# A change to a kernel

A Trainium2 kernel in raw Bass. Each change is traced through the code before it is run; then its result is given, and at the end why.

## The inputs

From the reference program:

~~~python
kernel_name = 'mk_dlrm_tower_d1_rec_r8_2349a2'
~~~

The reference program's inputs, by name, type and shape:

~~~text
r_dense_features: float32 [512, 128]
ids: int32 [512, 26]
tbl_0: float32 [125000, 128]
tbl_1: float32 [12500, 128]
tbl_2: float32 [1250, 128]
tbl_3: float32 [1250, 128]
tbl_4: float32 [12500, 128]
tbl_5: float32 [1000, 128]
tbl_6: float32 [1000, 128]
tbl_7: float32 [1000, 128]
tbl_8: float32 [1250, 128]
tbl_9: float32 [12500, 128]
tbl_10: float32 [12500, 128]
tbl_11: float32 [1250, 128]
tbl_12: float32 [12500, 128]
tbl_13: float32 [12500, 128]
tbl_14: float32 [1250, 128]
tbl_15: float32 [12500, 128]
tbl_16: float32 [1000, 128]
tbl_17: float32 [1250, 128]
tbl_18: float32 [12500, 128]
tbl_19: float32 [1000, 128]
tbl_20: float32 [1250, 128]
tbl_21: float32 [1250, 128]
tbl_22: float32 [1250, 128]
tbl_23: float32 [1250, 128]
tbl_24: float32 [1000, 128]
tbl_25: float32 [1250, 128]
W_top1: float32 [607, 512]
b_top1: float32 [512]
W_top2: float32 [512, 256]
b_top2: float32 [256]
W_top3: float32 [256, 1]
~~~

## The kernel

This version passes the check below.

~~~python
from contextlib import ExitStack
import concourse.bass as bass
from concourse import mybir
F32 = mybir.dt.float32
F32R = mybir.dt.float32r
I32 = mybir.dt.int32
ALU = mybir.AluOpType
ACT = mybir.ActivationFunctionType
P = 128
BATCH, D, FIELDS = 512, 128, 26
H1, H2 = 512, 256
TILES = BATCH // P
SLOTS = FIELDS + 1
PITCH = 32
QUADS = P // PITCH
OC1, OC2 = H1 // P, H2 // P
TABLE_ROWS = [125000, 12500, 1250, 1250, 12500, 1000, 1000, 1000, 1250, 12500, 12500, 1250, 12500,
              12500, 1250, 12500, 1000, 1250, 12500, 1000, 1250, 1250, 1250, 1250, 1000, 1250]
HOT = [5, 6, 7, 16, 19, 24, 2]
NHOT = len(HOT)
KP = 125
KP_A = 112
KTS = [TABLE_ROWS[f] // KP for f in HOT]
KT_MAX = max(KTS)
STEP_COUNTS = sorted(set(KTS))
ROW_ID_AT = [sum(n for n in STEP_COUNTS if n < kt) for kt in KTS]
KS_ACT = [[4, 5, 6] if 0 < i < NHOT - 1 else [4, 5] for i in range(NHOT)]
RUNS_DVE = [[(0, 2), (2, 4)] + [(k, min(k + 2, KTS[i])) for k in range(max(KS_ACT[i]) + 1, KTS[i], 2)]
            for i in range(NHOT)]
STEP_AT = [sum(KTS[:i]) for i in range(NHOT)]
HOT_STEPS, PART_STEPS, TABLE_RING = 24, 20, 3
EARLY = 1 + NHOT
DIRECT = 2
SLOT_TABLES = HOT + [f for f in range(FIELDS) if f not in HOT]
COLD = SLOT_TABLES[NHOT:]
COLD_AT = [sum(TABLE_ROWS[f] for f in COLD[:k]) for k in range(len(COLD))]
MAIN = 16
EXTRA_WIDTHS = [w for w in (4, 2, 1) if (len(COLD) - MAIN) & w]
EXTRA_AT = [MAIN + sum(EXTRA_WIDTHS[:n]) for n in range(len(EXTRA_WIDTHS))]
GATHERS = [(EXTRA_AT[n], w, p) for n, w in enumerate(EXTRA_WIDTHS) for p in range(0, P, P // w)]
GATHERS += [(0, MAIN, p) for p in range(0, P, P // MAIN)]
NG, NX = len(GATHERS), len(COLD) - MAIN
assert NX <= 4 and NG == len(COLD)
BATCHES = [(0, NX), (NX, NX + 4), (NX + 4, NX + 8), (NX + 8, NX + 12), (NX + 12, NX + 14), (NX + 14, NX + 16)]
NB = len(BATCHES)
USES = NB // 2
ROW_SETS = 2
PARTS, BANKS, PER_BANK, BANK = 4, 2, 4, 512
PER_PART = BANKS * PER_BANK
COLS = QUADS * SLOTS
CHUNKS = PARTS + 1
STEPS = 3
STRIPS = SLOTS // STEPS
STRIP_ROWS = [2, 5, 8, 11, 14, 18, 20, 24, 26]
STRIP_AT = [sum(STRIP_ROWS[:q]) for q in range(STRIPS)]
assert sum(STRIP_ROWS) == P and all(n >= STEPS * q + STEPS - 1 for q, n in enumerate(STRIP_ROWS))
def build(nc, ins, out):
    with ExitStack() as ctx:
        def sb(name, shape, dt=F32):
            return ctx.enter_context(nc.sbuf_tensor(name, shape, dt))
        def ps(name, shape):
            return ctx.enter_context(nc.psum_tensor(name, shape, F32))
        def sem(name):
            return ctx.enter_context(nc.semaphore(name))
        cold_ids = sb("cold_ids_sb", [P, TILES + 1, NG], I32)
        cold_rows = sb("cold_rows", [P, TILES, NG], I32)
        dense = sb("dense", [P, TILES, D])
        ident = sb("ident", [P, P])
        rows = sb("rows", [P, ROW_SETS, NG, D])
        dense_t = sb("dense_t", [P, TILES, P])
        early = sb("early", [P, EARLY, (TILES - DIRECT) * P])
        vecs = sb("vecs", [P, 2, P, PITCH])
        dots = sb("dots", [P, TILES, PARTS, STEPS, PITCH])
        w1_dense = sb("w1_dense", [P, 2, H1])
        w1_fold = sb("w1_fold", [P, H1])
        w1_dots = sb("w1_dots", [P, STEPS, H1])
        w2 = sb("w2", [P, OC1, H2])
        w3 = sb("w3", [P, OC2])
        b1 = sb("b1", [P, OC1])
        b2 = sb("b2", [P, OC2])
        h1 = sb("h1", [P, OC1, P])
        h2 = sb("h2", [P, OC2, P])
        y = sb("y", [P, TILES])
        hot_ids = sb("hot_ids", [NHOT, BATCH], I32)
        hot_ids_r = sb("hot_ids_r", [NHOT, BATCH], F32R)
        ones_row = sb("ones_row", [NHOT, NHOT, P], F32R)
        table = sb("table", [P, TABLE_RING, KT_MAX, D])
        table_hi = sb("table_hi", [P, PART_STEPS, D], F32R)
        table_lo = sb("table_lo", [P, PART_STEPS, D], F32R)
        row_id = sb("row_id", [P, sum(STEP_COUNTS)])
        minus_row_id = sb("minus_row_id", [P, sum(STEP_COUNTS)])
        distance = sb("distance", [P, max(len(ks) for ks in KS_ACT), BATCH])
        one_hot = sb("one_hot", [P, HOT_STEPS, BATCH], F32R)
        sums_even = sb("sums_even", [SLOTS, STRIPS * PARTS * STEPS * PITCH])
        sums = [x.rearrange("a (q h j g s) -> a q h j g s", q=STRIPS, h=PARTS, j=STEPS, s=QUADS)
                for x in (sums_even[:, :],
                          table[0:SLOTS].rearrange("a r k d -> a (r k d)")[:, 0:STRIPS * PARTS * STEPS * PITCH])]
        ps_dve = ps("ps_dve", [P, 4, P])
        ps_act = ps("ps_act", [P, 4, P])
        ps_gram = ps("ps_gram", [P, 2 * BANKS, BANK])
        ps_h_bank = ps("ps_h_bank", [P, 2, BANK])
        ps_h_dve = ps_h_bank[:, 0, 0:H1 // 2].rearrange("h (o p) -> h o p", p=P)
        ps_h_act = ps_h_bank[:, 1, 0:H1 // 2].rearrange("h (o p) -> h o p", p=P)
        ps_h2_dve = ps_h_bank[:, 0, H1 // 2:H1 // 2 + P]
        ps_h2_act = ps_h_bank[:, 1, H1 // 2:H1 // 2 + P]
        ps_y = ps_h_bank[:, 0, H1 // 2 + P:H1 // 2 + P + 1]
        ps_pick = ps_gram[:, 2:4, :]
        ps_ids_dve = ps_gram[:, 0:2, :]
        ps_ids_act = ps_h_bank
        s_ids = sem("s_ids")
        s_cold_rows = sem("s_cold_rows")
        s_dense = sem("s_dense")
        s_hot_ids = sem("s_hot_ids")
        s_table = [sem(f"s_table{i}") for i in range(NHOT)]
        s_w1_dense = sem("s_w1_dense")
        s_w = sem("s_w")
        s_small = sem("s_small")
        s_zero = sem("s_zero")
        s_ident = sem("s_ident")
        s_row_id = sem("s_row_id")
        s_minus = sem("s_minus")
        s_pad = sem("s_pad")
        s_w1_fold = sem("s_w1_fold")
        s_ones_row = sem("s_ones_row")
        s_hot_ids_r = sem("s_hot_ids_r")
        s_ps_ids = sem("s_ps_ids")
        s_distance = sem("s_distance")
        s_hi = sem("s_hi")
        s_lo = sem("s_lo")
        s_hot_dve = sem("s_hot_dve")
        s_hot_act = sem("s_hot_act")
        s_picked = sem("s_picked")
        s_pick_read = sem("s_pick_read")
        s_rows = [[sem(f"s_rows{r}_{g}") for g in range(NB)] for r in range(ROW_SETS)]
        s_dense_tp = sem("s_dense_tp")
        s_dense_read = sem("s_dense_read")
        s_tp = sem("s_tp")
        s_dve_read = sem("s_dve_read")
        s_act_read = sem("s_act_read")
        s_early = sem("s_early")
        s_gram = sem("s_gram")
        s_sums_dve = sem("s_sums_dve")
        s_sums_act = sem("s_sums_act")
        s_dots = [sem(f"s_dots{t}") for t in range(TILES)]
        s_dots_pool = sem("s_dots_pool")
        s_h1_dve = sem("s_h1_dve")
        s_h1_act = sem("s_h1_act")
        s_h2_dve = sem("s_h2_dve")
        s_h2_act = sem("s_h2_act")
        s_y = sem("s_y")
        s_h_dve_read = sem("s_h_dve_read")
        s_h_act_read = sem("s_h_act_read")
        s_h2_dve_read = sem("s_h2_dve_read")
        s_h2_act_read = sem("s_h2_act_read")
        s_y_read = sem("s_y_read")
        s_out = sem("s_out")
        def steps_made(steps, i, n=0):
            return sum(len(x) for x in steps[:i]) + n
        def picked_before(step, ring):
            return 0 if step < ring else 1 + max(i for i in range(NHOT) if STEP_AT[i] <= step - ring)
        def chunks_to(t, part, half=1):
            return t * CHUNKS + part + (half if part == PARTS - 1 else 0) + 1
        def uses_to(t, g):
            return t * USES + g // 2 + 1
        def evictions(t, g):
            n0, n1 = BATCHES[g]
            bank = ps_dve if g % 2 == 0 else ps_act
            first = [n for n in range(n0, n1) if n == n0 or GATHERS[n][0] != GATHERS[n - 1][0]]
            for a, b in zip(first, first[1:] + [n1]):
                slot, w, p0 = GATHERS[a]
                yield (vecs[:, t % 2, p0:p0 + (b - a) * (P // w), EARLY + slot:EARLY + slot + w],
                       bank[:, a - n0:b - n0, :].rearrange("d n (p f) -> d (n p) f", f=w))
        def own_sums(t, part, s, half=None):
            g0, n = (0, PER_PART) if half is None else (half * PER_BANK, PER_BANK)
            b0 = part % 2 * BANKS + (half or 0)
            src = ps_gram[PITCH * s:PITCH * s + SLOTS, b0:b0 + n // PER_BANK, :].rearrange(
                "a k (g c) -> a (k g) c", g=PER_BANK)[:, :, SLOTS * s:SLOTS * (s + 1)]
            return (sums[t % 2][:, :, part, :, g0:g0 + n, s], src.rearrange("a g (q j) -> a q j g", q=STRIPS))
        def strip(t, q):
            n = STRIP_ROWS[q]
            return (dots[STRIP_AT[q]:STRIP_AT[q] + n, t].rearrange("p h j m -> p (h j m)"),
                    sums[t % 2][0:n, q].rearrange("a h j g s -> a (h j g s)"))
        block = ctx.enter_context(nc.Block())
        @block.sync
        def _(sp):
            def load_table(i):
                whole = ins[f"tbl_{HOT[i]}"].rearrange("(p k) d -> p k d", k=KTS[i])
                if i >= TABLE_RING:
                    sp.wait_ge(s_lo, i - TABLE_RING + 1)
                sp.dma_start(table[0:KP_A, i % TABLE_RING, 0:KTS[i]], whole[0:KP_A]).then_inc(s_table[i], 16)
                sp.dma_start(table[KP_A:KP, i % TABLE_RING, 0:KTS[i]], whole[KP_A:KP]).then_inc(s_table[i], 16)
            def move_strips(t, strips):
                sp.wait_ge(s_sums_dve, chunks_to(t, PARTS - 1))
                sp.wait_ge(s_sums_act, chunks_to(t, PARTS - 1))
                for q in strips:
                    dst, src = strip(t, q)
                    sp.dma_start(dst, src).then_inc(s_dots[t], 16)
            sp.dma_start(cold_ids[:, :, :], ins["cold_ids"]).then_inc(s_ids, 16)
            sp.dma_start(hot_ids[:, :], ins["hot_ids"]).then_inc(s_hot_ids, 16)
            load_table(0)
            sp.dma_start(dense[:, :, :], ins["r_dense_features"].rearrange("(p t) d -> p t d", t=TILES)
                         ).then_inc(s_dense, 16)
            load_table(1)
            for i in range(2, NHOT):
                sp.wait_ge(s_hi, i - 1)
                load_table(i)
            sp.wait_ge(s_hi, NHOT - 1)
            sp.dma_start(w1_dense[:, :, :], ins["w1_dense"]).then_inc(s_w1_dense, 16)
            sp.dma_start(b1[:, :], ins["b_top1"]).then_inc(s_small, 16)
            sp.dma_start(b2[:, :], ins["b_top2"]).then_inc(s_small, 16)
            sp.dma_start(w3[:, :], ins["W_top3"]).then_inc(s_small, 16)
            sp.dma_start(w1_dots[:, :, :], ins["w1_dots"]).then_inc(s_w, 16)
            sp.dma_start(w2[:, :, :], ins["W_top2"]).then_inc(s_w, 16)
            move_strips(0, range(STRIPS))
            move_strips(1, range(STRIPS))
            move_strips(2, range(STRIPS))
            move_strips(3, range(0, STRIPS, 3))
            sp.wait_ge(s_y_read, TILES)
            sp.dma_start(out.rearrange("(p t) o -> p (t o)", t=TILES), y[:, :]).then_inc(s_out, 16)
            sp.wait_ge(s_out, 16)
        @block.gpsimd
        def _(pool):
            nc.gpsimd.memset(ident[:, :], 0.0).then_inc(s_zero, 1)
            for n in STEP_COUNTS:
                at = ROW_ID_AT[KTS.index(n)]
                nc.gpsimd.iota(row_id[:, at:at + n], [[1, n]], base=0, channel_multiplier=n,
                               allow_small_or_imprecise_dtypes=True).then_inc(s_row_id, 1)
            pool.wait_ge(s_zero, 1)
            nc.gpsimd.affine_select(out=ident[:, :], in_=ident[:, :], compare_op=ALU.not_equal, fill=1.0,
                                    base=0, pattern=[[-1, P]], channel_multiplier=1).then_inc(s_ident, 1)
            pool.wait_ge(s_cold_rows, 1)
            for t in range(TILES):
                for g, (n0, n1) in enumerate(BATCHES):
                    if t >= ROW_SETS:
                        pool.wait_ge(s_tp, (t - ROW_SETS) * NB + g + 1)
                    for n in range(n0, n1):
                        pool.indirect_dma_start(
                            out=rows[:, t % ROW_SETS, n, :], out_offset=None, in_=ins["cold"],
                            in_offset=bass.IndirectOffsetOnAxis(ap=cold_rows[:, t, n:n + 1], axis=0),
                        ).then_inc(s_rows[t % ROW_SETS][g], 16)
            t = TILES - 1
            pool.wait_ge(s_sums_dve, chunks_to(t, PARTS - 1))
            pool.wait_ge(s_sums_act, chunks_to(t, PARTS - 1))
            for q in range(2, STRIPS, 3):
                dst, src = strip(t, q)
                pool.dma_start(dst, src).then_inc(s_dots_pool, 16)
        @block.tensor
        def _(pe):
            def spread_ids(i):
                if i >= 2:
                    pe.wait_ge(s_hot_dve, steps_made(RUNS_DVE, i - 1))
                    pe.wait_ge(s_distance, steps_made(KS_ACT, i - 1))
                for bank in (ps_ids_dve, ps_ids_act):
                    last = pe.matmul(bank[:, i % 2, :], ones_row[:, i, :], hot_ids_r[:, :], start=True, stop=True)
                last.then_inc(s_ps_ids, 1)
            def pick(i):
                pe.wait_ge(s_hi, i + 1)
                if i >= 2:
                    pe.wait_ge(s_pick_read, i - 1)
                def products(k, part):
                    return pe.matmul(ps_pick[:, i % 2, :], part[0:KP, (STEP_AT[i] + k) % PART_STEPS, :],
                                     one_hot[0:KP, (STEP_AT[i] + k) % HOT_STEPS, :],
                                     start=(part is table_hi and k == 0), stop=(part is table_lo and k == KTS[i] - 1))
                for k in range(KTS[i]):
                    if k == 4 and i + 2 < NHOT:
                        spread_ids(i + 2)
                    if k in KS_ACT[i]:
                        pe.wait_ge(s_hot_act, steps_made(KS_ACT, i, KS_ACT[i].index(k) + 1))
                    for n, (k0, _) in enumerate(RUNS_DVE[i]):
                        if k == k0:
                            pe.wait_ge(s_hot_dve, steps_made(RUNS_DVE, i, n + 1))
                    products(k, table_hi)
                    if k == 1:
                        pe.wait_ge(s_lo, i + 1)
                        products(0, table_lo)
                    if k >= 1:
                        last = products(k, table_lo)
                last.then_inc(s_picked, 1)
            def transposes(t, g):
                n0, n1 = BATCHES[g]
                pe.wait_ge(s_rows[t % ROW_SETS][g], (t // ROW_SETS + 1) * 16 * (n1 - n0))
                if g % 2 == 0:
                    bank = ps_dve
                    if (t, g) == (0, 0):
                        pe.wait_ge(s_dense_read, 1)
                    else:
                        pe.wait_ge(s_dve_read, uses_to(t, g) - 1)
                else:
                    bank = ps_act
                    if (t, g) != (0, 1):
                        pe.wait_ge(s_act_read, uses_to(t, g) - 1)
                for n in range(n0, n1):
                    last = pe.transpose(bank[:, n - n0, :], rows[:, t % ROW_SETS, n, :], ident[:, :])
                last.then_inc(s_tp, 1)
            def gram(t, part, half=None):
                if part == 0:
                    if t < DIRECT:
                        pe.wait_ge(s_pick_read, NHOT)
                    else:
                        pe.wait_ge(s_early, t - DIRECT + 1)
                    pe.wait_ge(s_dve_read, uses_to(t, 0))
                g = 1 + part + (half or 0)
                pe.wait_ge(s_dve_read if g % 2 == 0 else s_act_read, uses_to(t, g))
                n = t * PARTS + part - 2
                if n >= 0 and not half:
                    pe.wait_ge(s_sums_dve, chunks_to(n // PARTS, n % PARTS))
                    pe.wait_ge(s_sums_act, chunks_to(n // PARTS, n % PARTS))
                for g in range(PER_PART) if half is None else range(half * PER_BANK, (half + 1) * PER_BANK):
                    p0 = QUADS * (part * PER_PART + g)
                    c0 = g % PER_BANK * P
                    last = pe.matmul(ps_gram[:, part % 2 * BANKS + g // PER_BANK, c0:c0 + COLS],
                                     vecs[:, t % 2, p0:p0 + QUADS, :], vecs[:, t % 2, p0:p0 + QUADS, 0:SLOTS],
                                     start=True, stop=True)
                last.then_inc(s_gram, 1)
            def layer_1_dense(t):
                if t == 0:
                    pe.wait_ge(s_w1_fold, 1)
                else:
                    pe.wait_ge(s_h2_act_read, t)
                    pe.wait_ge(s_y_read, t)
                for bank, o0 in ((ps_h_act, OC1 // 2), (ps_h_dve, 0)):
                    for o in range(OC1 // 2):
                        pe.matmul(bank[:, o, :], w1_fold[:, (o0 + o) * P:(o0 + o + 1) * P], dense_t[:, t, :],
                                  start=(o == 0), stop=False, skip_group_check=True)
            def layer_1(t):
                if t == 0:
                    pe.wait_ge(s_w, 32)
                if t < TILES - 1:
                    pe.wait_ge(s_dots[t], 16 * STRIPS)
                else:
                    pe.wait_ge(s_dots[t], 16 * (STRIPS - STRIPS // 3))
                    pe.wait_ge(s_dots_pool, 16 * (STRIPS // 3))
                for bank, o0, s_done in ((ps_h_act, OC1 // 2, s_h1_act), (ps_h_dve, 0, s_h1_dve)):
                    for o in range(OC1 // 2):
                        for j in range(STEPS):
                            last = pe.matmul(bank[:, o, :], w1_dots[:, j, (o0 + o) * P:(o0 + o + 1) * P],
                                             dots[:, t, :, j, :],
                                             start=False, stop=(j == STEPS - 1), skip_group_check=True)
                    last.then_inc(s_done, 1)
            def layer_2(t):
                pe.wait_ge(s_h_act_read, t * 2 + 2)
                for c in (2, 3):
                    pe.matmul(ps_h2_act, w2[:, c, P:2 * P], h1[:, c, :], start=(c == 2), stop=False)
                pe.wait_ge(s_h_dve_read, t * 2 + 2)
                for c in (2, 3, 0, 1):
                    last = pe.matmul(ps_h2_dve, w2[:, c, 0:P], h1[:, c, :], start=(c == 2), stop=(c == 1))
                last.then_inc(s_h2_dve, 1)
                for c in (0, 1):
                    last = pe.matmul(ps_h2_act, w2[:, c, P:2 * P], h1[:, c, :], start=False, stop=(c == 1))
                last.then_inc(s_h2_act, 1)
            def layer_3(t):
                if t == 0:
                    pe.wait_ge(s_small, 48)
                pe.wait_ge(s_h2_dve_read, t + 1)
                pe.wait_ge(s_h2_act_read, t + 1)
                for c in range(OC2):
                    last = pe.matmul(ps_y, h2[:, c, :], w3[:, c:c + 1], start=(c == 0), stop=(c == OC2 - 1))
                last.then_inc(s_y, 1)
            pe.wait_ge(s_ones_row, 1)
            pe.wait_ge(s_hot_ids_r, 1)
            spread_ids(0)
            spread_ids(1)
            pe.wait_ge(s_ident, 1)
            pe.wait_ge(s_dense, 16)
            for t in range(TILES):
                last = pe.transpose(ps_dve[:, t, :], dense[:, t, :], ident[:, :])
            last.then_inc(s_dense_tp, 1)
            pick(0)
            pick(1)
            transposes(0, 0)
            pick(2)
            transposes(0, 1)
            pick(3)
            transposes(0, 2)
            pick(4)
            transposes(0, 3)
            pick(5)
            transposes(0, 4)
            transposes(0, 5)
            pick(6)
            transposes(1, 0)
            pe.wait_ge(s_pad, 2)
            pe.wait_ge(s_dense_read, 2)
            gram(0, 0)
            transposes(1, 1)
            gram(0, 1)
            transposes(1, 2)
            gram(0, 2)
            gram(0, 3, 0)
            gram(0, 3, 1)
            transposes(1, 3)
            gram(1, 0)
            transposes(1, 4)
            gram(1, 1)
            transposes(1, 5)
            gram(1, 2)
            gram(1, 3, 0)
            gram(1, 3, 1)
            layer_1_dense(0)
            transposes(2, 0)
            layer_1(0)
            transposes(2, 1)
            layer_2(0)
            gram(2, 0)
            layer_3(0)
            transposes(2, 2)
            layer_1_dense(1)
            gram(2, 1)
            transposes(2, 3)
            layer_1(1)
            gram(2, 2)
            layer_2(1)
            transposes(2, 4)
            gram(2, 3, 0)
            layer_3(1)
            transposes(2, 5)
            gram(2, 3, 1)
            layer_1_dense(2)
            transposes(3, 0)
            transposes(3, 1)
            gram(3, 0)
            layer_1(2)
            transposes(3, 2)
            layer_2(2)
            gram(3, 1)
            layer_3(2)
            layer_1_dense(3)
            transposes(3, 3)
            gram(3, 2)
            transposes(3, 4)
            gram(3, 3, 0)
            transposes(3, 5)
            gram(3, 3, 1)
            layer_1(3)
            layer_2(3)
            layer_3(3)
        @block.vector
        def _(dve):
            dve.wait_ge(s_ident, 1)
            nc.vector.tensor_copy(ones_row[:, :, :], ident[0:NHOT, 0:NHOT].unsqueeze(2).to_broadcast([NHOT, NHOT, P])
                                  ).then_inc(s_ones_row, 1)
            nc.vector.memset(vecs[:, 0, :, SLOTS:PITCH], 0.0).then_inc(s_pad, 1)
            dve.wait_ge(s_ids, 16)
            nc.vector.tensor_tensor(cold_rows[:, :, :], cold_ids[:, 0:TILES, :],
                                    cold_ids[:, TILES:TILES + 1, :].to_broadcast([P, TILES, NG]), ALU.add
                                    ).then_inc(s_cold_rows, 1)
            nc.vector.memset(vecs[:, 1, :, SLOTS:PITCH], 0.0).then_inc(s_pad, 1)
            dve.wait_ge(s_row_id, len(STEP_COUNTS))
            def read_transposed(t, g):
                dve.wait_ge(s_tp, t * NB + g + 1)
                for dst, src in evictions(t, g):
                    last = nc.vector.tensor_copy(dst, src)
                last.then_inc(s_dve_read, 1)
            def one_hots(i, n):
                k0, k1 = RUNS_DVE[i][n]
                at, shape = ROW_ID_AT[i], [KP, k1 - k0, BATCH]
                if n == 0:
                    dve.wait_ge(s_ps_ids, i + 1)
                before = picked_before(STEP_AT[i] + k1 - 1, HOT_STEPS)
                if before >= 1:
                    dve.wait_ge(s_picked, before)
                m = (STEP_AT[i] + k0) % HOT_STEPS
                nc.vector.tensor_tensor(
                    one_hot[0:KP, m:m + k1 - k0, :], ps_ids_dve[0:KP, i % 2, :].unsqueeze(1).to_broadcast(shape),
                    row_id[0:KP, at + k0:at + k1].unsqueeze(2).to_broadcast(shape), ALU.is_equal
                    ).then_inc(s_hot_dve, 1)
            def low_part(i):
                dve.wait_ge(s_hi, i + 1)
                for k0, k1, m in part_runs(i):
                    last = nc.vector.tensor_sub(table_lo[0:KP, m:m + k1 - k0], table[0:KP, i % TABLE_RING, k0:k1],
                                                table_hi[0:KP, m:m + k1 - k0].bitcast(F32))
                last.then_inc(s_lo, 1)
            for i in range(NHOT):
                one_hots(i, 0)
                low_part(i)
                if i == 2:
                    dve.wait_ge(s_dense_tp, 1)
                    nc.vector.tensor_copy(dense_t[:, :, :], ps_dve[:, :, :]).then_inc(s_dense_read, 1)
                if i == 3:
                    read_transposed(0, 0)
                if i == 5:
                    read_transposed(0, 2)
                for n in range(1, len(RUNS_DVE[i])):
                    one_hots(i, n)
                if i == 2:
                    dve.wait_ge(s_dense_read, 1)
                    nc.vector.tensor_copy(vecs[:, :, :, 0], dense_t[:, 0:DIRECT, :])
                    nc.vector.tensor_copy(early[:, 0, :].rearrange("d (t p) -> d t p", p=P), dense_t[:, DIRECT:TILES, :]
                                          ).then_inc(s_dense_read, 1)
            read_transposed(0, 4)
            read_transposed(1, 0)
            def read_sums(t, part, half=None):
                dve.wait_ge(s_gram, chunks_to(t, part, 1 if half is None else half))
                if part == 0 and t >= 2:
                    dve.wait_ge(s_dots[t - 2], 16 * STRIPS)
                for s in (0, 1):
                    last = nc.vector.tensor_copy(*own_sums(t, part, s, half))
                last.then_inc(s_sums_dve, 1)
            def relu_1(t):
                if t == 0:
                    dve.wait_ge(s_small, 48)
                dve.wait_ge(s_h1_dve, t + 1)
                for o in range(OC1 // 2):
                    nc.vector.tensor_scalar(h1[:, o, :], ps_h_dve[:, o, :], b1[:, o:o + 1], 0.0,
                                            ALU.add, ALU.max).then_inc(s_h_dve_read, 1)
            def relu_2(t):
                dve.wait_ge(s_h2_dve, t + 1)
                nc.vector.tensor_scalar(h2[:, 0, :], ps_h2_dve, b2[:, 0:1], 0.0,
                                        ALU.add, ALU.max).then_inc(s_h2_dve_read, 1)
            def read_y(t):
                dve.wait_ge(s_y, t + 1)
                nc.vector.tensor_copy(y[:, t:t + 1], ps_y).then_inc(s_y_read, 1)
            read_sums(0, 0)
            read_sums(0, 1)
            read_transposed(1, 2)
            read_sums(0, 2)
            read_sums(0, 3, 0)
            read_sums(0, 3, 1)
            dve.wait_ge(s_w1_dense, 16)
            nc.vector.tensor_add(w1_fold[:, :], w1_dense[:, 0, :], w1_dense[:, 1, :]).then_inc(s_w1_fold, 1)
            read_sums(1, 0)
            read_transposed(1, 4)
            read_sums(1, 1)
            read_sums(1, 2)
            read_sums(1, 3, 0)
            read_sums(1, 3, 1)
            read_transposed(2, 0)
            relu_1(0)
            relu_2(0)
            read_sums(2, 0)
            read_y(0)
            read_transposed(2, 2)
            read_sums(2, 1)
            relu_1(1)
            read_sums(2, 2)
            relu_2(1)
            read_transposed(2, 4)
            read_sums(2, 3, 0)
            read_y(1)
            read_sums(2, 3, 1)
            read_transposed(3, 0)
            read_sums(3, 0)
            relu_1(2)
            read_transposed(3, 2)
            relu_2(2)
            read_sums(3, 1)
            read_y(2)
            read_sums(3, 2)
            read_transposed(3, 4)
            read_sums(3, 3, 0)
            read_sums(3, 3, 1)
            relu_1(3)
            relu_2(3)
            read_y(3)
        @block.scalar
        def _(act):
            act.wait_ge(s_hot_ids, 16)
            nc.scalar.copy(hot_ids_r[:, :], hot_ids[:, :]).then_inc(s_hot_ids_r, 1)
            act.wait_ge(s_row_id, len(STEP_COUNTS))
            nc.scalar.mul(minus_row_id[:, :], row_id[:, :], -1.0).then_inc(s_minus, 1)
            def read_picked(i):
                act.wait_ge(s_picked, i + 1)
                nc.scalar.copy(vecs[:, :, :, 1 + i], ps_pick[:, i % 2, 0:DIRECT * P].rearrange(
                    "d (t p) -> d t p", p=P))
                nc.scalar.copy(early[:, 1 + i, :], ps_pick[:, i % 2, DIRECT * P:]).then_inc(s_pick_read, 1)
            def read_transposed(t, g):
                act.wait_ge(s_tp, t * NB + g + 1)
                for dst, src in evictions(t, g):
                    last = nc.scalar.copy(dst, src)
                last.then_inc(s_act_read, 1)
            def place_early(t):
                act.wait_ge(s_gram, chunks_to(t - 2, PARTS - 1))
                n = t - DIRECT
                nc.scalar.copy(vecs[:, t % 2, :, 0:EARLY].rearrange("d p f -> d f p"),
                               early[:, :, n * P:(n + 1) * P]).then_inc(s_early, 1)
            def round_table(i):
                act.wait_ge(s_table[i], 32)
                before = picked_before(STEP_AT[i] + KTS[i] - 1, PART_STEPS)
                if before >= 1:
                    act.wait_ge(s_picked, before)
                for k0, k1, m in part_runs(i):
                    last = nc.scalar.copy(table_hi[0:KP, m:m + k1 - k0], table[0:KP, i % TABLE_RING, k0:k1])
                last.then_inc(s_hi, 1)
            def distances(i):
                if i >= 1:
                    act.wait_ge(s_hot_act, steps_made(KS_ACT, i))
                act.wait_ge(s_ps_ids, i + 1)
                at = ROW_ID_AT[i]
                for n, k in enumerate(KS_ACT[i]):
                    nc.scalar.activation(distance[0:KP, n, :], ps_ids_act[0:KP, i % 2, :], ACT.Abs,
                                         bias=minus_row_id[0:KP, at + k:at + k + 1]).then_inc(s_distance, 1)
            def one_hots(i):
                before = picked_before(STEP_AT[i] + max(KS_ACT[i]), HOT_STEPS)
                if before >= 1:
                    act.wait_ge(s_picked, before)
                for n, k in enumerate(KS_ACT[i]):
                    act.wait_ge(s_distance, steps_made(KS_ACT, i, n + 1))
                    nc.scalar.activation(one_hot[0:KP, (STEP_AT[i] + k) % HOT_STEPS, :], distance[0:KP, n, :], ACT.Relu,
                                         bias=1.0, scale=-1.0).then_inc(s_hot_act, 1)
            round_table(0)
            act.wait_ge(s_minus, 1)
            for i in range(NHOT):
                distances(i)
                if i >= 2:
                    read_picked(i - 2)
                if i == 3:
                    read_transposed(0, 1)
                if i == 5:
                    read_transposed(0, 3)
                one_hots(i)
                if i + 1 < NHOT:
                    round_table(i + 1)
            read_picked(NHOT - 2)
            read_transposed(0, 5)
            read_picked(NHOT - 1)
            def read_sums(t, part, half=None):
                act.wait_ge(s_gram, chunks_to(t, part, 1 if half is None else half))
                if part == 0 and t >= 2:
                    act.wait_ge(s_dots[t - 2], 16 * STRIPS)
                for s in (2, 3):
                    last = nc.scalar.copy(*own_sums(t, part, s, half))
                last.then_inc(s_sums_act, 1)
            def relu_1(t):
                if t == 0:
                    act.wait_ge(s_small, 48)
                act.wait_ge(s_h1_act, t + 1)
                for o in range(OC1 // 2, OC1):
                    nc.scalar.activation(h1[:, o, :], ps_h_act[:, o - OC1 // 2, :], ACT.Relu,
                                         bias=b1[:, o:o + 1]).then_inc(s_h_act_read, 1)
            def relu_2(t):
                act.wait_ge(s_h2_act, t + 1)
                nc.scalar.activation(h2[:, 1, :], ps_h2_act, ACT.Relu, bias=b2[:, 1:2]).then_inc(s_h2_act_read, 1)
            def move_strips(t, strips):
                act.wait_ge(s_sums_dve, chunks_to(t, PARTS - 1))
                act.wait_ge(s_sums_act, chunks_to(t, PARTS - 1))
                for q in strips:
                    dst, src = strip(t, q)
                    act.dma_start(dst, src).then_inc(s_dots[t], 16)
            read_sums(0, 0)
            read_transposed(1, 1)
            read_sums(0, 1)
            read_sums(0, 2)
            read_sums(0, 3, 0)
            read_sums(0, 3, 1)
            read_transposed(1, 3)
            read_sums(1, 0)
            read_sums(1, 1)
            read_transposed(1, 5)
            place_early(2)
            read_sums(1, 2)
            read_sums(1, 3, 0)
            read_sums(1, 3, 1)
            relu_1(0)
            read_transposed(2, 1)
            relu_2(0)
            read_sums(2, 0)
            place_early(3)
            read_sums(2, 1)
            read_transposed(2, 3)
            relu_1(1)
            read_sums(2, 2)
            relu_2(1)
            read_sums(2, 3, 0)
            read_transposed(2, 5)
            read_sums(2, 3, 1)
            read_transposed(3, 1)
            read_sums(3, 0)
            relu_1(2)
            relu_2(2)
            read_sums(3, 1)
            read_transposed(3, 3)
            read_sums(3, 2)
            read_sums(3, 3, 0)
            read_transposed(3, 5)
            read_sums(3, 3, 1)
            move_strips(3, range(1, STRIPS, 3))
            relu_1(3)
            relu_2(3)
def part_runs(i):
    m = STEP_AT[i] % PART_STEPS
    n = min(KTS[i], PART_STEPS - m)
    return [(0, n, m)] + ([(n, KTS[i], 0)] if n < KTS[i] else [])
def lay_out(inputs):
    import numpy as np
    arrays = {n: np.ascontiguousarray(inputs[n]) for n in ["r_dense_features"] + [f"tbl_{f}" for f in HOT]}
    arrays["cold"] = np.concatenate([np.asarray(inputs[f"tbl_{f}"]) for f in COLD], axis=0)
    ids = np.asarray(inputs["ids"]).reshape(P, TILES, FIELDS)
    arrays["hot_ids"] = np.ascontiguousarray(ids[:, :, HOT].transpose(2, 1, 0).reshape(NHOT, BATCH))
    cold_ids = np.empty((P, TILES + 1, NG), ids.dtype)
    for n, (slot, w, p0) in enumerate(GATHERS):
        for k in range(w):
            cold_ids[k::w, 0:TILES, n] = ids[p0:p0 + P // w, :, COLD[slot + k]]
            cold_ids[k::w, TILES, n] = COLD_AT[slot + k]
    arrays["cold_ids"] = cold_ids
    w1 = np.asarray(inputs["W_top1"])
    pairs = w1[D:D + SLOTS * (SLOTS - 1) // 2]
    row_of = {pair: r for r, pair in enumerate((a, b) for a in range(SLOTS) for b in range(a + 1, SLOTS))}
    vector = [0] + [1 + f for f in SLOT_TABLES]
    arrays["w1_dense"] = np.ascontiguousarray(np.stack([w1[:D], w1[-D:]], axis=1))
    w1_dots = np.zeros((P, STEPS, H1), w1.dtype)
    for b in range(SLOTS):
        for a in range(b):
            w1_dots[STRIP_AT[b // STEPS] + a, b % STEPS] = pairs[row_of[min(vector[a], vector[b]),
                                                                       max(vector[a], vector[b])]]
    arrays["w1_dots"] = w1_dots
    arrays["b_top1"] = np.ascontiguousarray(np.asarray(inputs["b_top1"]).reshape(OC1, P).T)
    arrays["b_top2"] = np.ascontiguousarray(np.asarray(inputs["b_top2"]).reshape(OC2, P).T)
    arrays["W_top2"] = np.ascontiguousarray(np.asarray(inputs["W_top2"]).reshape(OC1, P, H2).transpose(1, 0, 2))
    arrays["W_top3"] = np.ascontiguousarray(np.asarray(inputs["W_top3"]).reshape(OC2, P).T)
    return arrays
def kernel(**inputs):
    import concourse.bacc as bacc
    from concourse.bass_utils import run_bass_kernel_spmd
    nc = bacc.Bacc("TRN2", target_bir_lowering=False, num_devices=1)
    arrays = lay_out(inputs)
    ins = {n: nc.dram_tensor(f"in_{n}", a.shape, mybir.dt.from_np(a.dtype), kind="ExternalInput").ap()
           for n, a in arrays.items()}
    out = nc.dram_tensor("out_y", (BATCH, 1), F32, kind="ExternalOutput").ap()
    build(nc, ins, out)
    r = run_bass_kernel_spmd(nc, [{f"in_{n}": a for n, a in arrays.items()}], core_ids=[0])
    return r.results[0]["out_y"]
~~~

## The check

Each version is built for the chip and then run in the instruction-level simulator with its race detector on. The run must end, and the outputs must be finite and agree with the reference within bounds. A version can fail by a data race, a semaphore race, a deadlock, NaN or inf, wrong values, a read of memory that it has not written, or a refusal by the build. The simulator fills memory that was never written with NaN and refuses most reads of bytes that still belong to an earlier tile.

## Change 1, to the kernel above

~~~diff
--- before.py
+++ after.py
@@ -91,6 +91,7 @@
         minus_row_id = sb("minus_row_id", [P, sum(STEP_COUNTS)])
         distance = sb("distance", [P, max(len(ks) for ks in KS_ACT), BATCH])
         one_hot = sb("one_hot", [P, HOT_STEPS, BATCH], F32R)
+        shift = sb("shift", [SLOTS, 2 * P])
         sums_even = sb("sums_even", [SLOTS, STRIPS * PARTS * STEPS * PITCH])
         sums = [x.rearrange("a (q h j g s) -> a q h j g s", q=STRIPS, h=PARTS, j=STEPS, s=QUADS)
                 for x in (sums_even[:, :],
@@ -104,6 +105,7 @@
         ps_h2_dve = ps_h_bank[:, 0, H1 // 2:H1 // 2 + P]
         ps_h2_act = ps_h_bank[:, 1, H1 // 2:H1 // 2 + P]
         ps_y = ps_h_bank[:, 0, H1 // 2 + P:H1 // 2 + P + 1]
+        ps_moved = ps_dve[:, 0, 0:STEPS * PITCH]
         ps_pick = ps_gram[:, 2:4, :]
         ps_ids_dve = ps_gram[:, 0:2, :]
         ps_ids_act = ps_h_bank
@@ -143,6 +145,9 @@
         s_sums_act = sem("s_sums_act")
         s_dots = [sem(f"s_dots{t}") for t in range(TILES)]
         s_dots_pool = sem("s_dots_pool")
+        s_shift = sem("s_shift")
+        s_moved = sem("s_moved")
+        s_moved_read = sem("s_moved_read")
         s_h1_dve = sem("s_h1_dve")
         s_h1_act = sem("s_h1_act")
         s_h2_dve = sem("s_h2_dve")
@@ -176,10 +181,12 @@
             src = ps_gram[PITCH * s:PITCH * s + SLOTS, b0:b0 + n // PER_BANK, :].rearrange(
                 "a k (g c) -> a (k g) c", g=PER_BANK)[:, :, SLOTS * s:SLOTS * (s + 1)]
             return (sums[t % 2][:, :, part, :, g0:g0 + n, s], src.rearrange("a g (q j) -> a q j g", q=STRIPS))
+        def h2_places(t):
+            return (ps_h2_dve, ps_h2_act) if t < TILES - 1 else (ps_gram[:, 0, 0:P], ps_gram[:, 1, 0:P])
         def strip(t, q):
-            n = STRIP_ROWS[q]
-            return (dots[STRIP_AT[q]:STRIP_AT[q] + n, t].rearrange("p h j m -> p (h j m)"),
-                    sums[t % 2][0:n, q].rearrange("a h j g s -> a (h j g s)"))
+            n, parts = STRIP_ROWS[q], PARTS if t < TILES - 1 else PARTS - 1
+            return (dots[STRIP_AT[q]:STRIP_AT[q] + n, t, 0:parts].rearrange("p h j m -> p (h j m)"),
+                    sums[t % 2][0:n, q, 0:parts].rearrange("a h j g s -> a (h j g s)"))
         block = ctx.enter_context(nc.Block())
         @block.sync
         def _(sp):
@@ -190,8 +197,9 @@
                 sp.dma_start(table[0:KP_A, i % TABLE_RING, 0:KTS[i]], whole[0:KP_A]).then_inc(s_table[i], 16)
                 sp.dma_start(table[KP_A:KP, i % TABLE_RING, 0:KTS[i]], whole[KP_A:KP]).then_inc(s_table[i], 16)
             def move_strips(t, strips):
-                sp.wait_ge(s_sums_dve, chunks_to(t, PARTS - 1))
-                sp.wait_ge(s_sums_act, chunks_to(t, PARTS - 1))
+                last_part = PARTS - 1 if t < TILES - 1 else PARTS - 2
+                sp.wait_ge(s_sums_dve, chunks_to(t, last_part))
+                sp.wait_ge(s_sums_act, chunks_to(t, last_part))
                 for q in strips:
                     dst, src = strip(t, q)
                     sp.dma_start(dst, src).then_inc(s_dots[t], 16)
@@ -214,7 +222,7 @@
             move_strips(0, range(STRIPS))
             move_strips(1, range(STRIPS))
             move_strips(2, range(STRIPS))
-            move_strips(3, range(0, STRIPS, 3))
+            move_strips(3, range(0, STRIPS, 2))
             sp.wait_ge(s_y_read, TILES)
             sp.dma_start(out.rearrange("(p t) o -> p (t o)", t=TILES), y[:, :]).then_inc(s_out, 16)
             sp.wait_ge(s_out, 16)
@@ -239,9 +247,9 @@
                             in_offset=bass.IndirectOffsetOnAxis(ap=cold_rows[:, t, n:n + 1], axis=0),
                         ).then_inc(s_rows[t % ROW_SETS][g], 16)
             t = TILES - 1
-            pool.wait_ge(s_sums_dve, chunks_to(t, PARTS - 1))
-            pool.wait_ge(s_sums_act, chunks_to(t, PARTS - 1))
-            for q in range(2, STRIPS, 3):
+            pool.wait_ge(s_sums_dve, chunks_to(t, PARTS - 2))
+            pool.wait_ge(s_sums_act, chunks_to(t, PARTS - 2))
+            for q in range(1, STRIPS, 2):
                 dst, src = strip(t, q)
                 pool.dma_start(dst, src).then_inc(s_dots_pool, 16)
         @block.tensor
@@ -328,8 +336,9 @@
                 if t < TILES - 1:
                     pe.wait_ge(s_dots[t], 16 * STRIPS)
                 else:
-                    pe.wait_ge(s_dots[t], 16 * (STRIPS - STRIPS // 3))
-                    pe.wait_ge(s_dots_pool, 16 * (STRIPS // 3))
+                    pe.wait_ge(s_dots[t], 16 * (STRIPS - STRIPS // 2))
+                    pe.wait_ge(s_dots_pool, 16 * (STRIPS // 2))
+                    pe.wait_ge(s_moved_read, 1)
                 for bank, o0, s_done in ((ps_h_act, OC1 // 2, s_h1_act), (ps_h_dve, 0, s_h1_dve)):
                     for o in range(OC1 // 2):
                         for j in range(STEPS):
@@ -337,16 +346,31 @@
                                              dots[:, t, :, j, :],
                                              start=False, stop=(j == STEPS - 1), skip_group_check=True)
                     last.then_inc(s_done, 1)
+            def move_last_part():
+                t, part = TILES - 1, PARTS - 1
+                pe.wait_ge(s_shift, 2)
+                pe.wait_ge(s_sums_dve, chunks_to(t, part))
+                pe.wait_ge(s_sums_act, chunks_to(t, part))
+                for q in range(STRIPS):
+                    n = STRIP_ROWS[q]
+                    last = pe.matmul(ps_moved, shift[0:n, P - STRIP_AT[q]:2 * P - STRIP_AT[q]],
+                                     sums[t % 2][0:n, q, part].rearrange("a j g s -> a (j g s)"),
+                                     start=(q == 0), stop=(q == STRIPS - 1))
+                last.then_inc(s_moved, 1)
             def layer_2(t):
+                h2_dve, h2_act = h2_places(t)
+                first = (2, 3) if t == TILES - 1 else ()
                 pe.wait_ge(s_h_act_read, t * 2 + 2)
                 for c in (2, 3):
-                    pe.matmul(ps_h2_act, w2[:, c, P:2 * P], h1[:, c, :], start=(c == 2), stop=False)
+                    pe.matmul(h2_act, w2[:, c, P:2 * P], h1[:, c, :], start=(c == 2), stop=False)
+                for c in first:
+                    pe.matmul(h2_dve, w2[:, c, 0:P], h1[:, c, :], start=(c == 2), stop=False)
                 pe.wait_ge(s_h_dve_read, t * 2 + 2)
-                for c in (2, 3, 0, 1):
-                    last = pe.matmul(ps_h2_dve, w2[:, c, 0:P], h1[:, c, :], start=(c == 2), stop=(c == 1))
+                for c in (0, 1) if first else (2, 3, 0, 1):
+                    last = pe.matmul(h2_dve, w2[:, c, 0:P], h1[:, c, :], start=(c == 2), stop=(c == 1))
                 last.then_inc(s_h2_dve, 1)
                 for c in (0, 1):
-                    last = pe.matmul(ps_h2_act, w2[:, c, P:2 * P], h1[:, c, :], start=False, stop=(c == 1))
+                    last = pe.matmul(h2_act, w2[:, c, P:2 * P], h1[:, c, :], start=False, stop=(c == 1))
                 last.then_inc(s_h2_act, 1)
             def layer_3(t):
                 if t == 0:
@@ -407,30 +431,31 @@
             layer_1_dense(1)
             gram(2, 1)
             transposes(2, 3)
+            transposes(2, 4)
+            gram(2, 2)
+            transposes(2, 5)
+            gram(2, 3, 0)
+            gram(2, 3, 1)
             layer_1(1)
-            gram(2, 2)
+            transposes(3, 0)
             layer_2(1)
-            transposes(2, 4)
-            gram(2, 3, 0)
             layer_3(1)
-            transposes(2, 5)
-            gram(2, 3, 1)
+            transposes(3, 1)
             layer_1_dense(2)
-            transposes(3, 0)
-            transposes(3, 1)
             gram(3, 0)
             layer_1(2)
             transposes(3, 2)
             layer_2(2)
             gram(3, 1)
             layer_3(2)
+            transposes(3, 3)
             layer_1_dense(3)
-            transposes(3, 3)
             gram(3, 2)
             transposes(3, 4)
+            transposes(3, 5)
             gram(3, 3, 0)
-            transposes(3, 5)
             gram(3, 3, 1)
+            move_last_part()
             layer_1(3)
             layer_2(3)
             layer_3(3)
@@ -439,11 +464,11 @@
             dve.wait_ge(s_ident, 1)
             nc.vector.tensor_copy(ones_row[:, :, :], ident[0:NHOT, 0:NHOT].unsqueeze(2).to_broadcast([NHOT, NHOT, P])
                                   ).then_inc(s_ones_row, 1)
-            nc.vector.memset(vecs[:, 0, :, SLOTS:PITCH], 0.0).then_inc(s_pad, 1)
             dve.wait_ge(s_ids, 16)
             nc.vector.tensor_tensor(cold_rows[:, :, :], cold_ids[:, 0:TILES, :],
                                     cold_ids[:, TILES:TILES + 1, :].to_broadcast([P, TILES, NG]), ALU.add
                                     ).then_inc(s_cold_rows, 1)
+            nc.vector.memset(vecs[:, 0, :, SLOTS:PITCH], 0.0).then_inc(s_pad, 1)
             nc.vector.memset(vecs[:, 1, :, SLOTS:PITCH], 0.0).then_inc(s_pad, 1)
             dve.wait_ge(s_row_id, len(STEP_COUNTS))
             def read_transposed(t, g):
@@ -505,7 +530,7 @@
                                             ALU.add, ALU.max).then_inc(s_h_dve_read, 1)
             def relu_2(t):
                 dve.wait_ge(s_h2_dve, t + 1)
-                nc.vector.tensor_scalar(h2[:, 0, :], ps_h2_dve, b2[:, 0:1], 0.0,
+                nc.vector.tensor_scalar(h2[:, 0, :], h2_places(t)[0], b2[:, 0:1], 0.0,
                                         ALU.add, ALU.max).then_inc(s_h2_dve_read, 1)
             def read_y(t):
                 dve.wait_ge(s_y, t + 1)
@@ -518,6 +543,9 @@
             read_sums(0, 3, 1)
             dve.wait_ge(s_w1_dense, 16)
             nc.vector.tensor_add(w1_fold[:, :], w1_dense[:, 0, :], w1_dense[:, 1, :]).then_inc(s_w1_fold, 1)
+            nc.vector.memset(shift[:, :], 0.0).then_inc(s_shift, 1)
+            dve.wait_ge(s_shift, 1)
+            nc.vector.tensor_copy(shift[:, P:P + SLOTS], ident[0:SLOTS, 0:SLOTS]).then_inc(s_shift, 1)
             read_sums(1, 0)
             read_transposed(1, 4)
             read_sums(1, 1)
@@ -531,14 +559,14 @@
             read_y(0)
             read_transposed(2, 2)
             read_sums(2, 1)
+            read_transposed(2, 4)
+            read_sums(2, 2)
+            read_sums(2, 3, 0)
+            read_sums(2, 3, 1)
             relu_1(1)
-            read_sums(2, 2)
+            read_transposed(3, 0)
             relu_2(1)
-            read_transposed(2, 4)
-            read_sums(2, 3, 0)
             read_y(1)
-            read_sums(2, 3, 1)
-            read_transposed(3, 0)
             read_sums(3, 0)
             relu_1(2)
             read_transposed(3, 2)
@@ -549,6 +577,9 @@
             read_transposed(3, 4)
             read_sums(3, 3, 0)
             read_sums(3, 3, 1)
+            dve.wait_ge(s_moved, 1)
+            nc.vector.tensor_copy(dots[:, TILES - 1, PARTS - 1].rearrange("p j m -> p (j m)"), ps_moved
+                                  ).then_inc(s_moved_read, 1)
             relu_1(3)
             relu_2(3)
             read_y(3)
@@ -629,13 +660,7 @@
                                          bias=b1[:, o:o + 1]).then_inc(s_h_act_read, 1)
             def relu_2(t):
                 act.wait_ge(s_h2_act, t + 1)
-                nc.scalar.activation(h2[:, 1, :], ps_h2_act, ACT.Relu, bias=b2[:, 1:2]).then_inc(s_h2_act_read, 1)
-            def move_strips(t, strips):
-                act.wait_ge(s_sums_dve, chunks_to(t, PARTS - 1))
-                act.wait_ge(s_sums_act, chunks_to(t, PARTS - 1))
-                for q in strips:
-                    dst, src = strip(t, q)
-                    act.dma_start(dst, src).then_inc(s_dots[t], 16)
+                nc.scalar.activation(h2[:, 1, :], h2_places(t)[1], ACT.Relu, bias=b2[:, 1:2]).then_inc(s_h2_act_read, 1)
             read_sums(0, 0)
             read_transposed(1, 1)
             read_sums(0, 1)
@@ -657,12 +682,12 @@
             place_early(3)
             read_sums(2, 1)
             read_transposed(2, 3)
+            read_sums(2, 2)
+            read_transposed(2, 5)
+            read_sums(2, 3, 0)
+            read_sums(2, 3, 1)
             relu_1(1)
-            read_sums(2, 2)
             relu_2(1)
-            read_sums(2, 3, 0)
-            read_transposed(2, 5)
-            read_sums(2, 3, 1)
             read_transposed(3, 1)
             read_sums(3, 0)
             relu_1(2)
@@ -670,10 +695,9 @@
             read_sums(3, 1)
             read_transposed(3, 3)
             read_sums(3, 2)
+            read_transposed(3, 5)
             read_sums(3, 3, 0)
-            read_transposed(3, 5)
             read_sums(3, 3, 1)
-            move_strips(3, range(1, STRIPS, 3))
             relu_1(3)
             relu_2(3)
 def part_runs(i):
~~~

### Trace

1. Hunks in order:
- `shift` is a new SBUF tensor, [27, 256] F32.
- `ps_moved` is a new name for `ps_dve[:, 0, 0:96]`.
- `s_shift`, `s_moved` and `s_moved_read` are added.
- `h2_places(3)` puts layer 2's output in `ps_gram` banks 0 and 1.
- `strip(3, q)` carries parts 0..2 only.
- SP and Pool split the nine strips of tile 3 and wait for part 2; ACT's `move_strips` is gone.
- `layer_1(3)` has new counts and waits for `s_moved_read`.
- `move_last_part` is added, and `layer_2` is reordered for t=3.
- The PE order changes from `transposes(2, 3)` on.
- One pad memset moves behind the `cold_rows` add.
- DVE fills `shift` and copies `ps_moved` into `dots`; the DVE and ACT orders follow PE's.

2. Space. Do the 1024 new bytes fit? Counts: NG=19, KTS=[8,8,8,8,8,8,10]. Up to `rows`: 380+304+2048+512+19456=22700. `dense_t`, `early`, `vecs`, `dots`: 49152, giving 71852. Weights, biases, h1, h2, y: 19504, giving 91356. Hot ids and `ones_row`: 7680, giving 99036. `table`, hi, lo: 35840, giving 134876. Row ids, `distance`, `one_hot`, `sums_even`: 144+6144+49152+13824, giving 204140. With `shift` it is 205164 of about 212992 bytes. It fits. PSUM gains only names and stays at 8 banks.

3. Is `shift` complete and right? DVE memsets all of it and increments; `dve.wait_ge(s_shift, 1)` orders the copy behind the memset; PE waits for 2. `ident` is complete by DVE's first wait. Row a holds 1 at column 128+a. The window `P - STRIP_AT[q]:2 * P - STRIP_AT[q]` puts that at output partition a+STRIP_AT[q]. STRIP_AT = 0,2,7,15,26,40,58,78,102. For q=0 the window is 128..256; for q=4, 102..230, so a=0 lands on 26; for q=8, 26..154, so a=25 lands on 127. Each output partition gets one product by 1 and zeros otherwise. n is at most 26, inside the 27 rows.

4. The moving operand `sums[1][0:n, q, 3]` flattens j=3, g=8, s=4 to 96 adjacent elements, matching `ps_moved` and `dots[:, 3, 3]` with j=3, m=32. DVE writes s=0,1 and ACT s=2,3 over all 27 rows. PE waits for chunks_to(3,3)=15+3+1+1=20 on both semaphores, the last values, so all bytes are written and finite. Both operands are F32 in SBUF and the output is within one bank.

5. Does `ps_moved` overwrite unread transposes? The last user of `ps_dve` is transposes(3,4). gram(3,3,0) has g=4 and waits `s_dve_read` >= uses_to(3,4)=12, which is that eviction. The bank is free. The q=0 matmul alone has start, the other eight accumulate, and `s_moved` is on the ninth. The Trainium skill's PSUM page says matmuls complete in program order, so the count covers all. DVE reads the bank only then, and PE writes it no more.

6. Tile 3's strips. SP takes q=0,2,4,6,8: 80 on `s_dots[3]`; 16*(9-4)=80. Pool takes q=1,3,5,7: 64; 16*4=64. Both waits need the full total, so early engine increments cannot satisfy them. The movers wait for chunks_to(3,2)=18, by when parts 0..2 are written. Do DMAs touch part 3 while it is written? `0:parts` stops at h=3 on both sides, so sums reads and dots writes are disjoint from part 3. DVE fills `dots[:, 3, 3]` on all 128 partitions, and `pe.wait_ge(s_moved_read, 1)` covers it. The removed ACT block drops only its own waits and its increments, whose counts SP and Pool now supply.

7. Layer 2 at t=3. `ps_gram` banks 0 and 1 last held gram(3,2); part 3 uses banks 2 and 3. The wait for 20 on both sums semaphores in `move_last_part` precedes on PE, so those reads are done. The first four matmuls need h1 chunks 2 and 3, written by ACT: `s_h_act_read` >= 8. DVE may be reading `ps_h_bank` bank 0 meanwhile, a different bank. Chunks 0 and 1 follow `s_h_dve_read` >= 8. The two outputs have separate banks, so neither start clears the other's bits. `relu_2(3)` reads the same places. `ps_y` stays in `ps_h_bank`, written after `s_h2_dve_read` 4, hence after relu_1(3) in DVE's order.

8. Does a moved transposition or gram break the open layer-1 sums? Between layer_1_dense(1) and layer_1(1) are grams and transposes only, none in `ps_h_bank`. layer_2(1) and layer_3(1) finish before layer_1_dense(2), which waits for h2_act_read 2 and y_read 2. Between dense(2) and layer_1(2) is gram(3,0); after dense(3) come gram, transposes and `ps_moved`. No start hits those banks.

9. Deadlock, tile 2. gram(2,1) needs dve_read 8 and sums 10. transposes(2,3) needs act_read 7; (2,4) needs dve_read 8. gram(2,2) needs act_read 8, which ACT gives after sums(2,1). (2,5) needs act_read 8. gram(2,3,0) needs dve_read 9: DVE reads (2,4) right after sums(2,1). gram(2,3,1) needs act_read 9: ACT reads (2,5) after sums(2,2), already produced. Both engines then reach relu_1(1), which PE now issues after the grams. DVE's read_transposed(3,0) stands before relu_2(1), and PE has transposes(3,0) before layer_2(1). No cycle.

10. Tile 3. ACT does relu_2(1), then (3,1), then sums(3,0); PE does layer_3(1), transposes(3,1), dense(2), gram(3,0), where early is 2. Transposes(3,2) needs dve_read 10, given. DVE: relu_1(2), (3,2), relu_2(2), sums(3,1), y(2), and PE has gram(3,1) before layer_3(2). transposes(3,3) needs act_read 10. gram(3,2) needs act_read 11, after ACT's sums(3,1). transposes(3,4) needs dve_read 11 and (3,5) act_read 11, both available. DVE's sums(3,2), (3,4) and ACT's sums(3,2), (3,5) then feed gram(3,3,0) and gram(3,3,1). DVE blocks on `s_moved` only after its last sums, which is all PE needs from it. SP's move_strips(2) needs 15, met before L1(2). It ends.

11. Buffer reuse under the new order. `vecs[:, 0]` for (2,4) and (2,5) was last read by gram(0,*); `vecs[:, 1]` for (3,*) by gram(1,*), whose sums both engines have consumed before. s_gram and s_tp increments keep their tile order. sums[1] for t=3 still waits `s_dots[1]` 144. The moved memset still precedes PE's `s_pad` 2 wait, and nothing reads the pad columns earlier.

12. Weighing: no fault found. The riskiest new access is `ps_moved` in `ps_dve`, closed by gram(3,3,0)'s wait for `s_dve_read` 12; next are layer 2's `ps_gram` banks, closed by the wait for 20. The forecast is a pass.

Verdict before the run: it passes the check (chance of passing: 93 in 100).

### Result

The version passed the check. It also gave the right result on a Trainium2 chip.

## Why change 1 passed

A near version failed with a data race:

~~~text
PsumBankConflict: PSUM bank conflict (core 0): DVE READ(ps_h_bank) and the earlier PE WRITE(ps_h_bank) both use PSUM bank 6, partitions 0-31, and nothing orders them: the earlier instruction is PE instruction #263 and engine DVE is only synchronized with PE instructions through #255.
Prior Instruction I-781 :  PE Matmult out=[dt.float32@ps_h_bank_set+256:[[1024, 128], [1, 128]]] in=[dt.float32@h1_set+384:[[512, 128], [1, 128]], dt.float32@w2_set+768:[[1024, 128], [1, 128]]] start_tensor_calc=False stop_tensor_calc=False tile_size=(128, 128) tile_position=(0, 0) 
[cut]
~~~

From that version to this one (the hunks that bear on the fault; one other is left out):

~~~diff
--- before.py
+++ after.py
@@ -182,4 +182,6 @@
                 "a k (g c) -> a (k g) c", g=PER_BANK)[:, :, SLOTS * s:SLOTS * (s + 1)]
             return (sums[t % 2][:, :, part, :, g0:g0 + n, s], src.rearrange("a g (q j) -> a q j g", q=STRIPS))
+        def h2_places(t):
+            return (ps_h2_dve, ps_h2_act) if t < TILES - 1 else (ps_gram[:, 0, 0:P], ps_gram[:, 1, 0:P])
         def strip(t, q):
             n, parts = STRIP_ROWS[q], PARTS if t < TILES - 1 else PARTS - 1
@@ -357,15 +359,17 @@
                 last.then_inc(s_moved, 1)
             def layer_2(t):
+                h2_dve, h2_act = h2_places(t)
+                first = (2, 3) if t == TILES - 1 else ()
                 pe.wait_ge(s_h_act_read, t * 2 + 2)
                 for c in (2, 3):
-                    pe.matmul(ps_h2_act, w2[:, c, P:2 * P], h1[:, c, :], start=(c == 2), stop=False)
-                for c in (2, 3):
-                    pe.matmul(ps_h2_dve, w2[:, c, 0:P], h1[:, c, :], start=(c == 2), stop=False)
+                    pe.matmul(h2_act, w2[:, c, P:2 * P], h1[:, c, :], start=(c == 2), stop=False)
+                for c in first:
+                    pe.matmul(h2_dve, w2[:, c, 0:P], h1[:, c, :], start=(c == 2), stop=False)
                 pe.wait_ge(s_h_dve_read, t * 2 + 2)
-                for c in (0, 1):
-                    last = pe.matmul(ps_h2_dve, w2[:, c, 0:P], h1[:, c, :], start=False, stop=(c == 1))
+                for c in (0, 1) if first else (2, 3, 0, 1):
+                    last = pe.matmul(h2_dve, w2[:, c, 0:P], h1[:, c, :], start=(c == 2), stop=(c == 1))
                 last.then_inc(s_h2_dve, 1)
                 for c in (0, 1):
-                    last = pe.matmul(ps_h2_act, w2[:, c, P:2 * P], h1[:, c, :], start=False, stop=(c == 1))
+                    last = pe.matmul(h2_act, w2[:, c, P:2 * P], h1[:, c, :], start=False, stop=(c == 1))
                 last.then_inc(s_h2_act, 1)
             def layer_3(t):
@@ -527,5 +531,5 @@
             def relu_2(t):
                 dve.wait_ge(s_h2_dve, t + 1)
-                nc.vector.tensor_scalar(h2[:, 0, :], ps_h2_dve, b2[:, 0:1], 0.0,
+                nc.vector.tensor_scalar(h2[:, 0, :], h2_places(t)[0], b2[:, 0:1], 0.0,
                                         ALU.add, ALU.max).then_inc(s_h2_dve_read, 1)
             def read_y(t):
~~~

The weakest place is `layer_2`, where matmuls for the DVE half can be issued before `pe.wait_ge(s_h_dve_read, t * 2 + 2)`. `ps_h2_dve` and `ps_h_dve` share index 0 of `ps_h_bank`, and DVE's `relu_1` may still be reading there.

The near version issued chunks 2 and 3 to `ps_h2_dve` before that wait on every tile. Its message shows this matmul. The output `ps_h_bank_set+256` is `ps_h2_dve`. `h1_set+384` with `w2_set+768` is c=3 of the DVE half. Bank 6 is that index, since `ps_dve`, `ps_act` and `ps_gram` take six banks. The reader is likely `relu_1`; the message names neither it nor the tile.

The PSUM page gives the rule: two engines on one bank and quadrant collide even at disjoint columns, and the message reports such a pair with nothing ordering it.

This version has `first` empty for t=0..2, so `(2, 3, 0, 1)` all follow the wait. For t=3 `h2_places` sends the early pair to `ps_gram[:, 0, 0:P]`. That bank last held gram(3,2), and `move_last_part` has waited for 20 on both `s_sums_dve` and `s_sums_act`, after its reads. `relu_2` reads the same place through `h2_places(t)[0]`.

The trace in hindsight. The forecast was right. Step 7 decided it: it saw that DVE may still read `ps_h_bank` bank 0 and that the early pair goes elsewhere, with reads of gram(3,2) behind the wait for 20. It treats t=3 only; tiles 0 to 2 keep the pair behind `s_h_dve_read`, which it leaves unsaid. Step 12 puts `ps_moved` first, though the near run broke in the `layer_2` lines. Recounted and agreeing: 205164 bytes, 80 and 64 for the strips, 18, 20 and 12. The pass bears out the deadlock walk of steps 9 and 10, and the chip's right result agrees with it.

To carry over. When matmuls are hoisted above a wait for another engine's PSUM reads, find the bank of their output, not only its columns. If that engine may still be reading the bank, check that the output moved to a bank whose last readers an earlier wait covers.
